# Transformer block: causal ALiBi attention, layer norms and a gated feed-forward

A Trainium2 kernel in raw Bass, and a series of changes to it. Each change is traced through the code, then its result is given.

The kernel loops over batches and, within a batch, over four sets of four heads, each set divided into 16 places at which the tensor and vector engines issue their share of the work. The tensor engine passes projections, transposes and score blocks to the vector engine through the three banks of `v_ring`, counted by `v_filled` and `v_freed`, and passes exponent inputs to the scalar engine through the three banks of `a_ring`. Row maxima are taken ahead of their set by `max_unit`, stored in `row_max`, transposed and loaded into `q_stack`, so that the score product already has the maximum subtracted. Products with the values accumulate in `pv_bank`, and feed-forward products accumulate in `ffn_bank` between the attention steps. All order between engines comes from hand-placed semaphores; at the start `idle_products` multiplies a constant buffer into `ffn_bank`, and that output is thrown away.

## The inputs

The reference program's inputs, by name, type and shape:

~~~text
L0_attn_x: float32 [4, 512, 128]
L0_attn_w_attn: float32 [128, 384]
L0_attn_b_attn: float32 [384]
L0_attn_w_proj: float32 [128, 128]
L0_attn_b_proj: float32 [128]
L0_ffn_gate_w: float32 [8, 128]
L0_ffn_gate_b: float32 [8]
L0_ffn_rms_w: float32 [8]
L0_ffn_w1: float32 [8, 128, 256]
L0_ffn_b1: float32 [8, 256]
L0_ffn_w2: float32 [8, 256, 128]
L0_ffn_b2: float32 [8, 128]
~~~

## The kernel

This version passes the check below. Parts that the changes do not touch are left out, as marked.

~~~python
from contextlib import ExitStack
from concourse import mybir
ALU = mybir.AluOpType
ACT = mybir.ActivationFunctionType
AX = mybir.AxisListType
F32 = mybir.dt.float32
F32R = mybir.dt.float32r
BF16 = mybir.dt.bfloat16
I32 = mybir.dt.int32
P = 128
QUADS = 4
QR = P // QUADS
TERMS = 3
MASKED = -3.0e38
MASKED_SCORE = -1.0e30
EPS_LN = 1e-5
EPS_F32 = 1.1920929e-07
EPS_GATE = 1e-6
RSQRT_GUESS = 0x5F3759DF
V_BANKS, A_BANKS = 3, 3
KINDS = 3
ROW_D, ROW_Q, CONST_TERM = 16, 4, 3
ALIBI_D, MAX_D = 4, 6
MAX_ROWS = MAX_D * ROW_D + CONST_TERM
C_IDENT, C_MASK, C_KEY, C_QUERY, C_QUAD = 0, 128, 640, 1152, 1156
PLACES = 16
EARLY_PLAN = {
    "max": (-1, 0, 2, 3, 4, 5, 6, 8, 8, 9, 11, 11), "take_max": (12,),
    "exp": (4, 4, 5, 6, 8, 8, 9, 11, 11, 13, 14, 14), "pv": (11, 15), "pv_last": (0,),
}
LATER_PLAN = {
    "max": (-1, -1, 2, 3, 4, 5, 6, 7, 8, 9, 10, 11), "take_max": (13,),
    "exp": (4, 5, 6, 7, 8, 9, 10, 10, 12, 13, 14, 15), "pv": (12, 15), "pv_last": (0,),
}
STAGES = {
    "y_low": (2, 14, 0), "y_high": (0, 4, 1), "y_norm": (0, 5, 1), "attention": (0, 7, 1),
    "z_norm": (0, 13, 1), "z": (0, 15, 1), "logits": (2, 4, 1), "route": (2, 13, 1), "gates": (3, 13, 1),
    "ffn": (1, 14, 2), "x_stats": (0, 15, -1), "x_norm": (1, 7, -1), "x": (1, 10, -1), "k": (1, 12, -1),
    "q": (1, 15, -1), "v": (1, 14, -1), "b2": (2, 15, 0),
}
SCALAR_STAGES = {
    "k_high": (1, 7, -1), "q_high": (1, 11, -1), "gates": (3, 1, 1),
}
TILES = (5, 1, 5, 5)
LAST_TILES = (2, 2, 4)
FFN1_AT = (1, 1, 2, 2, 4)
FFN2_AT = (4, 7, 9, 11, 14)
FFN_TAIL_AT, LOGITS_TAIL_AT = 4, 8
def due(stages, b, s, k, batches):
    return [(name, b - behind) for name, (step, place, behind) in stages.items()
            if (s, k) == (step, place) and 0 <= b - behind < batches]
def block_kernel(nc, x, w_attn, w_proj, w1, w2, columns, rows, consts, out):
    B, T, C = x.shape
    H = 16
    D = C // H
    NT = w2.shape[1]
    E = (columns.shape[1] - NT - 2) // 2
    TB = T // P
    SETS = H // QUADS
    UNITS = KINDS * QUADS
    HB = 6
    Q_LOADS = 16 * TERMS
    K_LOADS = 16 * 2
    K_LOW_LOADS = 16
    assert C == P and T == 512 and D == 8 and NT == 16
    MAX_BLOCKS = [[3], [2, 0], [1]]
    KEY_BLOCKS = [[0], [1, 3], [2]]
    KIND_AT = [0, 512, 1024]
    PCOLS = 1280
    with ExitStack() as ctx:
        def sb(name, shape, dt=F32):
            return ctx.enter_context(nc.sbuf_tensor(name, shape, dt))
        def bank(name):
            return ctx.enter_context(nc.psum_tensor(name, [P, 512], F32))
        def sem(name):
            return ctx.enter_context(nc.semaphore(name))
        cst = sb("cst", [P, C_QUAD + QUADS])
        ident = cst[:, C_IDENT:C_IDENT + P]
        zeros = sb("zeros", [P, T])
        ident_bf = sb("ident_bf", [P, P], BF16)
        score_mask = sb("score_mask", [P, P], BF16)
        w_attn_sb = sb("w_attn_sb", [P, 3 * C])
        w_attn_hi = sb("w_attn_hi", [P, 3 * C], F32R)
        w_attn_lo = sb("w_attn_lo", [P, 3 * C], F32R)
        w_proj_sb = sb("w_proj_sb", [P, C])
        w1_hi = sb("w1_hi", [P, NT * P], F32R)
        w1_lo = sb("w1_lo", [P, NT * P], F32R)
        w2_sb = sb("w2_sb", [P, NT, C])
        cols_sb = sb("cols_sb", [P, 2 * E + NT + 2])
        gate_sb = cols_sb[:, 0:E]
        b2_cols = cols_sb[:, E:2 * E]
        b1_cols = cols_sb[:, 2 * E:2 * E + NT]
        bq = cols_sb[:, 2 * E + NT:2 * E + NT + 1]
        bk = cols_sb[:, 2 * E + NT + 1:2 * E + NT + 2]
        gate_parts = sb("gate_parts", [P, 2 * E], F32R)
        rows_sb = sb("rows_sb", [P, 2 * C + 2 * E])
        bv_rows = rows_sb[:, 0:C]
        b_proj_rows = rows_sb[:, C:2 * C]
        gate_b_rows = rows_sb[:, 2 * C:2 * C + E]
        rms_rows = rows_sb[:, 2 * C + E:2 * C + 2 * E]
        b2_sum = sb("b2_sum", [P, 1])
        x_in = sb("x_in", [P, TB, C])
        stats1 = sb("stats1", [P, TB, 6])
        mv1 = sb("mv1", [P, TB, 2])
        rstd1 = sb("rstd1", [P, TB])
        xn = sb("xn", [P, TB, C])
        xT_hi = sb("xT_hi", [P, T], F32R)
        xT_lo = sb("xT_lo", [P, T], F32R)
        q_full = sb("q_full", [P, T])
        k_full = sb("k_full", [P, T])
        q_hi = sb("q_hi", [P, T], F32R)
        q_lo = sb("q_lo", [P, T], F32R)
        k_hi = sb("k_hi", [P, T], F32R)
        k_lo = sb("k_lo", [P, T], F32R)
        q_stack = [sb(f"q_stack{i}", [P, SETS, T], F32R) for i in range(2)]
        k_stack = sb("k_stack", [P, SETS, QUADS, T], F32R)
        v_ones = [sb(f"v_ones{i}", [P, TB, SETS, QUADS, QR]) for i in range(2)]
        row_max = sb("row_max", [P, 2, TB * QUADS])
        unused = sb("unused", [P, V_BANKS, T], BF16)
        m_hi = sb("m_hi", [TB * QUADS, P], F32R)
        m_lo = sb("m_lo", [TB * QUADS, P], F32R)
        probs = sb("probs", [P, 2, QUADS, PCOLS])
        y_raw = sb("y_raw", [P, 2, T])
        rden = sb("rden", [P, 2, TB * QUADS, 2])
        y_norm = sb("y_norm", [P, TB * C])
        yT = sb("yT", [P, T])
        x_res = sb("x_res", [P, TB, C])
        xb_res = sb("xb_res", [P, TB, C])
        x2 = [sb(f"x2_{i}", [P, TB, C]) for i in range(2)]
        stats2 = sb("stats2", [P, TB, 6])
        mv2 = sb("mv2", [P, TB, 2])
        rstd2 = sb("rstd2", [P, TB])
        z = sb("z", [P, TB, C])
        zT_hi = sb("zT_hi", [P, T], F32R)
        zT_lo = sb("zT_lo", [P, T], F32R)
        var = sb("var", [P, 2, TB])
        mean_square = sb("mean_square", [P, TB])
        inverse_rms = sb("inverse_rms", [P, TB])
        lg = sb("lg", [P, TB, E])
        lg2 = sb("lg2", [P, TB, E])
        lge = sb("lge", [P, TB, E])
        rt = sb("rt", [P, 4, TB])
        gate = [sb(f"gate{i}", [P, TB]) for i in range(2)]
        hidden = sb("hidden", [P, HB, T])
        w1_sb = hidden[:, 0:NT * P // T, :].rearrange("p n t -> p (n t)")
        ffn_T = sb("ffn_T", [P, T])
        result = sb("result", [P, TB, C])
        v_ring = [bank(f"v_ring{i}") for i in range(V_BANKS)]
        a_ring = [bank(f"a_ring{i}") for i in range(A_BANKS)]
        pv_bank = bank("pv_bank")
        ffn_bank = bank("ffn_bank")
        x_loaded = sem("x_loaded")
        cst_loaded = sem("cst_loaded")
        mask_loaded = sem("mask_loaded")
        ident_set = sem("ident_set")
        warm_set = sem("warm_set")
        wa_loaded = sem("wa_loaded")
        rows_loaded = sem("rows_loaded")
        wp_loaded = sem("wp_loaded")
        w1_loaded = sem("w1_loaded")
        w2_loaded = sem("w2_loaded")
        xres_loaded = sem("xres_loaded")
        q_loaded = sem("q_loaded")
        k_loaded = [[sem(f"k_loaded{half}{q}") for q in range(QUADS)] for half in range(2)]
        k_low_loaded = [[sem(f"k_low_loaded{half}{q}") for q in range(QUADS)] for half in range(2)]
        m_loaded = sem("m_loaded")
        stored = sem("stored")
        wa_split = sem("wa_split")
        w1_split = sem("w1_split")
        v_const = sem("v_const")
        zeros_set = sem("zeros_set")
        mask_ready = sem("mask_ready")
        q_const = sem("q_const")
        k_const = sem("k_const")
        v_filled = sem("v_filled")
        v_freed = sem("v_freed")
        e_filled = sem("e_filled")
        e_freed = sem("e_freed")
        g_filled = sem("g_filled")
        g_freed = sem("g_freed")
        dve_step = sem("dve_step")
        xn_ready = sem("xn_ready")
        xT_ready = sem("xT_ready")
        q_ready = sem("q_ready")
        k_ready = sem("k_ready")
        q_split = sem("q_split")
        k_split = sem("k_split")
        pool_step = sem("pool_step")
        v_ready = sem("v_ready")
        max_ready = sem("max_ready")
        m_ready = sem("m_ready")
        pv_done = sem("pv_done")
        pv_evacuated = sem("pv_evacuated")
        y_norm_ready = sem("y_norm_ready")
        yT_ready = sem("yT_ready")
        xb_ready = sem("xb_ready")
        x_stats_ready = sem("x_stats_ready")
        z_stats_ready = sem("z_stats_ready")
        x_rstd_ready = sem("x_rstd_ready")
        z_rstd_ready = sem("z_rstd_ready")
        square_ready = sem("square_ready")
        logits_normed = sem("logits_normed")
        z_ready = sem("z_ready")
        zT_ready = sem("zT_ready")
        x2_ready = sem("x2_ready")
        gate_in = sem("gate_in")
        gate_exp = sem("gate_exp")
        ffn2_done = sem("ffn2_done")
        b2_ready = sem("b2_ready")
        ffn_evacuated = sem("ffn_evacuated")
        result_ready = sem("result_ready")
        x_view = x.rearrange("b (n p) c -> b p n c", p=P)
        out_view = out.rearrange("b (n p) c -> b p n c", p=P)
        def q_count(b):
            return Q_LOADS * b + 16 * max(0, b - 2)
        def next_set(b, s):
            return (b, s + 1) if s < SETS - 1 else (b + 1, 0)
        def plan(n):
            return EARLY_PLAN if n <= SETS else LATER_PLAN
        def planned(b, s, k, what):
            return [unit for unit, place in enumerate(plan(SETS * b + s)[what]) if place == k]
        def maxima_due(n, k):
            units = []
            for ahead in (1, 2):
                for unit, place in enumerate(plan(n + ahead - 1)["max"]):
                    at = place if (n + ahead) % SETS else max(place, 0)
                    if at == k - PLACES * (ahead - 1) and n + ahead < SETS * B:
                        units.append(((n + ahead) // SETS, (n + ahead) % SETS, unit))
            return units
# ... lines 230 to 236 left out
        def send_k(queue, part, half, g, q, loaded):
            rows = QR * q + half * QR // 2
            queue.dma_start(k_stack[ROW_Q * q + g::ROW_D, 2 * half:2 * half + 2, q, :].bitcast(F32),
                            part[rows:rows + QR // 2, :].bitcast(F32)).then_inc(loaded, 16)
        def inverse_sqrt(engine, settle, y, src, scale, eps, v, t, fused=False):
# ... lines 242 to 255 left out
        def _(sp):
            def load_x(b):
                if b >= 1:
                    sp.wait_ge(xn_ready, b)
                sp.dma_start(x_in[:], x_view[b]).then_inc(x_loaded, 16)
            def load_residual(b):
                if b >= 1:
                    sp.wait_ge(xb_ready, b)
                sp.dma_start(x_res[:], x_view[b]).then_inc(xres_loaded, 16)
            def load_q(b):
                if b >= 2:
                    sp.wait_ge(e_filled, UNITS * SETS * (b - 1))
                    sp.dma_start(q_stack[b % 2][MAX_ROWS:MAX_ROWS + 2 * ROW_D - CONST_TERM:ROW_Q, :, :].bitcast(F32),
                                 zeros[0:2 * QUADS * SETS, :]).then_inc(q_loaded, 16)
                if b < 2:
                    sp.wait_ge(q_const, SETS * (b + 1))
                for g, part in ((0, 0), (1, 0), (2, 1)):
                    sp.wait_ge(q_split, 2 * b + part + 1)
                    sp.dma_start(q_stack[b % 2][g::ROW_Q, :, :].bitcast(F32),
                                 (q_hi, q_lo)[part][:].bitcast(F32)).then_inc(q_loaded, 16)
            def load_k(b, half, quads=range(QUADS)):
                if b == 0:
                    sp.wait_ge(k_const, QUADS * (half + 1))
                else:
                    sp.wait_ge(e_filled, UNITS * (SETS * (b - 1) + 2 * half + 2))
                sp.wait_ge(k_split, 2 * b + 1)
                for q in quads:
                    for g in (0, 2):
                        send_k(sp, k_hi, half, g, q, k_loaded[half][q])
            def load_max(b, s):
                sp.wait_ge(m_ready, SETS * b + s + 1)
                for r, part in ((MAX_ROWS, m_hi), (MAX_ROWS + ROW_D, m_lo)):
                    sp.dma_start(q_stack[b % 2][r:r + ROW_D - CONST_TERM:ROW_Q, s, :].bitcast(F32),
                                 part[:].bitcast(F32)).then_inc(m_loaded, 16)
            def store(b):
                sp.wait_ge(result_ready, b + 1)
                sp.dma_start(out_view[b], result[:]).then_inc(stored, 16)
# ... lines 293 to 326 left out
        def _(pool):
            def split(src, hi, lo, done, step):
                pool.tensor_copy(hi, src).then_inc(done, 1)
                pool.wait_ge(done, step + 1)
                pool.tensor_tensor(lo, src, hi.bitcast(F32), ALU.subtract).then_inc(done, 1)
# ... lines 332 to 340 left out
            def set_ones(tile, e):
                slots = tile[:].rearrange("p n (s e) q i -> p (n s) e q i", e=2)[:, :, e, :, :]
                pool.memset(slots[:, :, :, 16 + 8 * e:24 + 8 * e], 1.0).then_inc(v_const, 1)
            def load_k_low(b, half):
                if b == 0:
                    pool.wait_ge(k_const, QUADS * (half + 1))
                else:
                    pool.wait_ge(e_filled, UNITS * (SETS * (b - 1) + 2 * half + 2))
                pool.wait_ge(k_split, 2 * b + 2)
                for q in range(QUADS):
                    send_k(pool, k_lo, half, 1, q, k_low_loaded[half][q])
            steps = [0]
            def settle(ins):
                steps[0] += 1
                ins.then_inc(pool_step, 1)
                pool.wait_ge(pool_step, steps[0])
            def x_rstd(b):
                pool.wait_ge(x_stats_ready, b + 1)
                inverse_sqrt(pool, settle, rstd1[:], mv1[:, :, 1], 1.0, EPS_LN, var[:, 0, :], var[:, 1, :])
                pool.sem_inc(x_rstd_ready, 1)
            def z_rstd(b):
                pool.wait_ge(z_stats_ready, b + 1)
                inverse_sqrt(pool, settle, rstd2[:], mv2[:, :, 1], 1.0, EPS_LN, var[:, 0, :], var[:, 1, :])
                pool.sem_inc(z_rstd_ready, 1)
            def norm_logits(b):
                pool.wait_ge(square_ready, b + 1)
                inverse_sqrt(pool, settle, inverse_rms[:], mean_square[:], 1.0 / E, EPS_F32, var[:, 0, :], var[:, 1, :])
                settle(pool.tensor_tensor(lg2[:], lg[:], inverse_rms[:].unsqueeze(2).to_broadcast([P, TB, E]), ALU.mult))
                pool.tensor_tensor(lg[:], lg2[:], rms_rows.unsqueeze(1).to_broadcast([P, TB, E]),
                                   ALU.mult).then_inc(logits_normed, 1)
# ... lines 371 to 418 left out
        def _(act):
            uses = [0]
            def a_bank():
                uses[0] += 1
                return a_ring[(uses[0] - 1) % A_BANKS]
            def exp_unit(b, s, kind, q):
                n = SETS * b + s
                unit = UNITS * n + QUADS * kind + q
                act.wait_ge(e_filled, unit + 1)
                if n >= 2 and kind == 0 and q == 0:
                    act.wait_ge(pv_done, n - 1)
                cols = 128 * sum(TB - j for j in KEY_BLOCKS[kind])
                act.activation(probs[:, n % 2, q, KIND_AT[kind]:KIND_AT[kind] + cols],
                               a_bank()[:, 0:cols], ACT.Exp).then_inc(e_freed, 1)
            def evacuate_pv(b, half):
                act.wait_ge(pv_done, SETS * b + 2 * half + 2)
                if b >= 1:
                    act.wait_ge(y_norm_ready, 2 * (b - 1) + half + 1)
                act.activation(y_raw[:, half, :], pv_bank[:], ACT.Copy).then_inc(pv_evacuated, 1)
# ... lines 438 to 447 left out
            def evacuate_ffn(b):
# ... lines 449 to 451 left out
                else:
                    act.wait_ge(result_ready, b)
                act.activation(ffn_T[:], ffn_bank[:], ACT.Identity, bias=b2_sum[:, 0:1]).then_inc(ffn_evacuated, 1)
            def gate_exponentials(b):
                act.wait_ge(gate_in, b + 1)
                act.activation(lge[:], lg2[:], ACT.Exp, scale=2.0).then_inc(gate_exp, 1)
# ... lines 458 to 466 left out
            def q_constants(i):
                for s in range(SETS):
                    act.activation(q_stack[i][:, s, :], zeros[:], ACT.Identity,
                                   bias=cst[:, C_QUERY + s:C_QUERY + s + 1]).then_inc(q_const, 1)
            def k_constants(half):
                for q in range(QUADS):
                    act.activation(k_stack[:, 2 * half:2 * half + 2, q, :],
                                   cst[:, C_KEY:C_KEY + T].unsqueeze(1).to_broadcast([P, 2, T]),
                                   ACT.Copy, scale=cst[:, C_QUAD + q:C_QUAD + q + 1]).then_inc(k_const, 1)
# ... lines 476 to 489 left out
            for b in range(B):
                for s in range(SETS):
# ... lines 492 to 500 left out
                    if s == 2:
                        evacuate_pv(b, 0)
                    for unit in range(UNITS):
                        exp_unit(b, s, unit // QUADS, unit % QUADS)
                        for stage, of in due(SCALAR_STAGES, b, s, unit, B):
                            if stage == "gates":
                                gate_exponentials(of)
                            if stage == "k_high" and of >= 1:
                                split_high(of, 0)
                            if stage == "q_high" and of >= 1:
                                split_high(of, 1)
            evacuate_pv(B - 1, 1)
            for m in range(sum(LAST_TILES), NT):
                gelu_tile(B - 2, m)
            for m in range(NT):
                gelu_tile(B - 1, m)
                if m == 1:
                    evacuate_ffn(B - 2)
                if m == NT - 3:
                    gate_exponentials(B - 1)
            evacuate_ffn(B - 1)
        @block.tensor
        def _(pe):
            uses = [0]
            a_uses = []
            def v_bank():
                n = uses[0]
                uses[0] += 1
                if n >= V_BANKS:
                    pe.wait_ge(v_freed, n - V_BANKS + 1)
                return v_ring[n % V_BANKS]
            def a_bank(freed, count):
                n = len(a_uses)
                a_uses.append((freed, count))
                if n >= A_BANKS:
                    pe.wait_ge(*a_uses[n - A_BANKS])
                return a_ring[n % A_BANKS]
            def split_product(dst, lhs, rhs):
                pe.matmul(dst, lhs[0], rhs[0], start=True, stop=False)
                pe.matmul(dst, lhs[0], rhs[1], start=False, stop=False)
                return pe.matmul(dst, lhs[1], rhs[0], start=False, stop=True)
            def idle_products(count):
                for _ in range(count):
                    pe.matmul(ffn_bank[:], unused[:, 0, 0:P], unused[:, 0, :], start=True, stop=True)
            def transpose_x(b):
                pe.wait_ge(xn_ready, b + 1)
                if b == 0:
                    pe.wait_ge(ident_set, 1)
                dst = v_bank()
                for n in range(TB):
                    last = pe.transpose(dst[:, n * P:(n + 1) * P], xn[:, n, :], ident)
                last.then_inc(v_filled, 1)
            def project_qk(b, part):
                pe.wait_ge(xT_ready, b + 1)
                if b == 0:
                    pe.wait_ge(wa_split, 2)
                cols = slice(part * C, (part + 1) * C)
                dst = v_bank()
                split_product(dst[:], (w_attn_hi[:, cols], w_attn_lo[:, cols]),
                              (xT_hi[:], xT_lo[:])).then_inc(v_filled, 1)
            def project_v(b):
                cols = slice(2 * C, 3 * C)
                dst = v_bank()
                for n in range(TB):
                    tok = slice(n * P, (n + 1) * P)
                    last = split_product(dst[:, tok], (xT_hi[:, tok], xT_lo[:, tok]),
                                         (w_attn_hi[:, cols], w_attn_lo[:, cols]))
                last.then_inc(v_filled, 1)
            def max_unit(b, s, k):
                if k == 0 and b < 2 and s == 0:
                    pe.wait_ge(q_const, SETS * (b + 1))
                if k == 0 and b == 0 and s % 2 == 0:
                    pe.wait_ge(k_const, QUADS * (s // 2 + 1))
                if k == 0:
                    pe.wait_ge(q_loaded, q_count(b + 1))
                q, kind = k // KINDS, k % KINDS
                if kind == 0 and s % 2 == 0:
                    pe.wait_ge(k_loaded[s // 2][q], K_LOADS * (b + 1))
                    pe.wait_ge(k_low_loaded[s // 2][q], K_LOW_LOADS * (b + 1))
                dst = v_bank()
                at = 0
                for n in MAX_BLOCKS[kind]:
                    last = pe.matmul(dst[:, at:at + P * (n + 1)], q_stack[b % 2][:, s, n * P:(n + 1) * P],
                                     k_stack[:, s, q, 0:P * (n + 1)], start=True, stop=True)
                    at += P * (n + 1)
                last.then_inc(v_filled, 1)
            def transpose_max(b, s):
                n = SETS * b + s
                pe.wait_ge(max_ready, n + 1)
                dst = v_bank()
                pe.transpose(dst[0:TB * QUADS, 0:P], row_max[:, n % 2, :], ident).then_inc(v_filled, 1)
            def exp_unit(b, s, k):
                n = SETS * b + s
                kind, q = k // QUADS, k % QUADS
                if n == 0 and k == 0:
                    pe.wait_ge(mask_ready, 2)
                if k == 0:
                    pe.wait_ge(m_loaded, 32 * (n + 1))
                dst = a_bank(e_freed, UNITS * n + k + 1)
                at = 0
                for j in KEY_BLOCKS[kind]:
                    pe.matmul(dst[:, at:at + P * (TB - j)], k_stack[:, s, q, j * P:(j + 1) * P],
                              q_stack[b % 2][:, s, j * P:T], start=(at == 0), stop=False, skip_group_check=True)
                    at += P * (TB - j)
                blocks = len(KEY_BLOCKS[kind])
                diagonal = dst[:].rearrange("p (a t) -> p a t", t=P)[:, 0::3, :][:, 0:blocks, :]
                pe.matmul(diagonal, ident_bf[:], score_mask[:].unsqueeze(1).to_broadcast([P, blocks, P]),
                          start=False, stop=True, skip_group_check=True).then_inc(e_filled, 1)
            def pv(b, s, kind):
                n = SETS * b + s
                pe.wait_ge(e_freed, UNITS * n + QUADS * (kind + 1))
                if kind == 0 and s == 0:
                    pe.wait_ge(v_ready, b + 1)
                    if b == 0:
                        pe.wait_ge(v_const, 2)
                    if b == 1:
                        pe.wait_ge(v_const, 4)
                if kind == 0 and s % 2 == 0 and n >= 2:
                    pe.wait_ge(pv_evacuated, n // 2)
                at = KIND_AT[kind]
                for j in KEY_BLOCKS[kind]:
                    cols = P * (TB - j)
                    for q in range(QUADS):
                        last = pe.matmul(pv_bank[QR * q:QR * (q + 1), j * P:T], v_ones[b % 2][:, j, s, q, :],
                                         probs[:, n % 2, q, at:at + cols],
                                         start=(s % 2 == 0 and j == 0), stop=(s % 2 == 1 and j == 2),
                                         tile_position=(0, QR * q), skip_group_check=True)
                    at += cols
                if kind == KINDS - 1:
                    last.then_inc(pv_done, 1)
            def transpose_y(b, half):
# ... lines 632 to 642 left out
            def project_y(b):
# ... lines 644 to 647 left out
                for n in range(TB):
                    last = pe.matmul(dst[:, n * P:(n + 1) * P], yT[:, n * P:(n + 1) * P], w_proj_sb[:],
                                     start=True, stop=True)
                last.then_inc(v_filled, 1)
            def transpose_z(b):
# ... lines 653 to 657 left out
            def logits(b):
# ... lines 659 to 662 left out
                for n in range(TB):
                    tok = slice(n * P, (n + 1) * P)
                    sums = dst[:, 2 * n * E:2 * (n + 1) * E]
                    pe.matmul(sums, zT_hi[:, tok], gate_parts[:], start=True, stop=False)
                    last = pe.matmul(sums, zT_lo[:, tok], gate_parts[:], start=False, stop=True)
                last.then_inc(v_filled, 1)
            def ffn1(b, m):
# ... lines 670 to 675 left out
            def ffn2(b, m):
# ... lines 677 to 680 left out
                if b >= 1 and m == 0:
                    pe.wait_ge(ffn_evacuated, b)
                pe.matmul(ffn_bank[:], w2_sb[:, m, :], hidden[:, n % HB, :], start=(m == 0),
                          stop=(m == NT - 1)).then_inc(ffn2_done, 1)
            def transpose_ffn(b):
                pe.wait_ge(ffn_evacuated, b + 1)
                dst = v_bank()
                for n in range(TB):
                    last = pe.transpose(dst[:, n * P:(n + 1) * P], ffn_T[:, n * P:(n + 1) * P], ident)
                last.then_inc(v_filled, 1)
            def side(b, s, k):
                for stage, of in due(STAGES, b, s, k, B):
                    if stage == "y_low":
                        transpose_y(of, 0)
                    if stage == "y_high":
                        transpose_y(of, 1)
                    if stage == "y_norm":
                        transpose_y_norm(of)
                    if stage == "attention":
                        project_y(of)
                    if stage == "z":
                        transpose_z(of)
                    if stage == "logits":
                        logits(of)
                    if stage == "ffn":
                        transpose_ffn(of)
                    if stage == "x":
                        transpose_x(of)
                    if stage == "q":
                        project_qk(of, 0)
                    if stage == "k":
                        project_qk(of, 1)
                    if stage == "v":
                        project_v(of)
                fb, tiles = chunk(b, s)
                for m, at in zip(tiles, FFN1_AT):
                    if k == at:
                        ffn1(fb, m)
                for m, at in zip(tiles, FFN2_AT):
                    if k == at:
                        ffn2(fb, m)
            pe.wait_ge(warm_set, 1)
            idle_products(18)
            transpose_x(0)
            idle_products(3)
            project_qk(0, 1)
            project_qk(0, 0)
            project_v(0)
            idle_products(12)
            for k in range(UNITS):
                max_unit(0, 0, k)
            transpose_max(0, 0)
            for k in range(PLACES):
                for unit in maxima_due(-1, k):
                    if unit[1] == 1:
                        max_unit(*unit)
            for b in range(B):
                for s in range(SETS):
                    n = SETS * b + s
                    for k in range(PLACES):
                        side(b, s, k)
                        for unit in maxima_due(SETS * b + s, k):
                            max_unit(*unit)
                        if planned(b, s, k, "take_max") and next_set(b, s)[0] < B:
                            transpose_max(*next_set(b, s))
                        for unit in planned(b, s, k, "exp"):
                            exp_unit(b, s, unit)
                        for kind in planned(b, s, k, "pv"):
                            pv(b, s, kind)
                        if planned(b, s, k, "pv_last") and n >= 1:
                            pv((n - 1) // SETS, (n - 1) % SETS, KINDS - 1)
            pv(B - 1, SETS - 1, KINDS - 1)
            tiles = range(sum(LAST_TILES), NT)
            for i, m in enumerate(tiles):
                ffn1(B - 2, m)
                if i >= 2:
                    ffn2(B - 2, m - 2)
                if i == 1:
                    transpose_y(B - 1, 1)
                if i == 2:
                    transpose_y_norm(B - 1)
                if i == 3:
                    project_y(B - 1)
            ffn2(B - 2, NT - 2)
            transpose_z(B - 1)
            ffn2(B - 2, NT - 1)
            for m in range(NT + 2):
                if m < NT:
                    ffn1(B - 1, m)
                if m == FFN_TAIL_AT:
                    transpose_ffn(B - 2)
                if m >= 2:
                    ffn2(B - 1, m - 2)
                if m == LOGITS_TAIL_AT:
                    logits(B - 1)
            transpose_ffn(B - 1)
        @block.vector
        def _(dve):
            uses = [0]
            steps = [0]
            def v_bank():
                uses[0] += 1
                dve.wait_ge(v_filled, uses[0])
                return v_ring[(uses[0] - 1) % V_BANKS]
            def settle(ins):
                steps[0] += 1
                ins.then_inc(dve_step, 1)
                dve.wait_ge(dve_step, steps[0])
            def split(src, hi, lo, freed, ready):
                settle(dve.tensor_copy(hi, src))
                settle(dve.tensor_tensor(lo, src, hi.bitcast(F32), ALU.subtract))
                dve.sem_inc(freed, 1)
                dve.sem_inc(ready, 1)
# ... lines 794 to 800 left out
            def normalise(src, mv, rstd, dst, ready):
                for n in range(TB):
                    ins = dve.tensor_scalar(dst[:, n, :], src[:, n, :], mv[:, n, 0:1], rstd[:, n:n + 1],
                                            ALU.subtract, ALU.mult)
                ins.then_inc(ready, 1)
            def take_x(b):
                dve.wait_ge(x_loaded, 16 * (b + 1))
                if b >= 1:
                    dve.wait_ge(xn_ready, b)
                statistics(x_in, stats1, mv1, x_stats_ready)
            def root_x():
                dve.wait_ge(x_stats_ready, 1)
                inverse_sqrt(dve, settle, rstd1[:], mv1[:, :, 1], 1.0, EPS_LN, rt[:, 0, :], rt[:, 1, :], fused=True)
                dve.sem_inc(x_rstd_ready, 1)
            def root_z(b):
                dve.wait_ge(z_stats_ready, b + 1)
                inverse_sqrt(dve, settle, rstd2[:], mv2[:, :, 1], 1.0, EPS_LN, rt[:, 0, :], rt[:, 1, :], fused=True)
                dve.sem_inc(z_rstd_ready, 1)
            def normalise_x(b):
                dve.wait_ge(x_stats_ready, b + 1)
                dve.wait_ge(x_rstd_ready, b + 1)
                if b >= 1:
                    dve.wait_ge(xT_ready, b)
                normalise(x_in, mv1, rstd1, xn, xn_ready)
            def normalise_z(b):
                dve.wait_ge(z_stats_ready, b + 1)
                dve.wait_ge(z_rstd_ready, b + 1)
                normalise(x2[b % 2], mv2, rstd2, z, z_ready)
            def take_xT(b):
                bank_ = v_bank()
                split(bank_[:], xT_hi[:], xT_lo[:], v_freed, xT_ready)
# ... lines 832 to 840 left out
            def split_q_low():
                dve.wait_ge(q_split, 1)
                dve.tensor_tensor(q_lo[:], q_full[:], q_hi[:].bitcast(F32), ALU.subtract).then_inc(q_split, 1)
            def take_k(b):
                bank_ = v_bank()
                if b == 0:
                    dve.wait_ge(rows_loaded, 32)
                else:
                    dve.wait_ge(k_split, 2 * b)
                settle(dve.tensor_scalar(k_full[:], bank_[:], bk, None, ALU.add))
                dve.sem_inc(v_freed, 1)
                dve.sem_inc(k_ready, 1)
            def take_v(b):
                bank_ = v_bank()
                if b < 2:
                    dve.wait_ge(v_const, 2 * (b + 1))
                else:
                    dve.wait_ge(pv_done, SETS * (b - 1))
                for s in range(SETS):
                    at = 8 * (s % 2)
                    src = bank_[:].rearrange("p (n q s i) -> p n q s i", n=TB, q=QUADS, s=SETS)[:, :, :, s, :]
                    bias = bv_rows.rearrange("p (a q s i) -> p a q s i", a=1, q=QUADS, s=SETS)[:, :, :, s, :]
                    ins = dve.tensor_tensor(v_ones[b % 2][:, :, s, :, at:at + D], src,
                                            bias.to_broadcast([P, TB, QUADS, D]), ALU.add)
                settle(ins)
                dve.sem_inc(v_freed, 1)
                dve.sem_inc(v_ready, 1)
            def max_unit(b, s, k):
                n = SETS * b + s
                q, kind = k // KINDS, k % KINDS
                bank_ = v_bank()
                at = 0
                for t in MAX_BLOCKS[kind]:
                    cols = P * (t + 1)
                    ins = dve.tensor_tensor_reduce(unused[:, (uses[0] - 1) % V_BANKS, at:at + cols],
                                                   bank_[:, at:at + cols],
                                                   cst[:, C_MASK + T - cols:C_MASK + T], 1.0, MASKED,
                                                   ALU.add, ALU.max,
                                                   row_max[:, n % 2, q * TB + t:q * TB + t + 1])
                    at += cols
                ins.then_inc(v_freed, 1)
                if k == UNITS - 1:
                    dve.wait_ge(v_freed, uses[0])
                    dve.sem_inc(max_ready, 1)
# ... lines 885 to 904 left out
            def take_yT(b):
                bank_ = v_bank()
                settle(dve.tensor_copy(yT[:], bank_[:]))
                dve.sem_inc(v_freed, 1)
                dve.sem_inc(yT_ready, 1)
# ... lines 910 to 916 left out
            def take_zT(b):
                bank_ = v_bank()
                if b >= 1:
                    dve.wait_ge(g_filled, NT * b)
                split(bank_[:], zT_hi[:], zT_lo[:], v_freed, zT_ready)
# ... lines 922 to 930 left out
            def route(b):
                dve.wait_ge(logits_normed, b + 1)
                settle(dve.tensor_reduce(rt[:, 3, :], lg[:], AX.X, ALU.max))
                dve.tensor_tensor(lg2[:], lg[:], rt[:, 3, :].unsqueeze(2).to_broadcast([P, TB, E]),
                                  ALU.subtract).then_inc(gate_in, 1)
# ... lines 936 to 947 left out
                    ins = dve.scalar_tensor_tensor(out=result[:, n, :], in0=bank_[:, n * P:(n + 1) * P],
                                                   scalar=gate[b % 2][:, n:n + 1], in1=x2[b % 2][:, n, :],
                                                   op0=ALU.mult, op1=ALU.add)
                settle(ins)
                dve.sem_inc(v_freed, 1)
                dve.sem_inc(result_ready, 1)
            def side(b, s, k):
                for stage, of in due(STAGES, b, s, k, B):
                    if stage == "y_low":
                        take_y(of, 0)
                    if stage == "y_high":
                        take_y(of, 1)
                    if stage == "y_norm":
                        take_yT(of)
                    if stage == "attention":
                        take_attention(of)
                    if stage == "z_norm":
                        normalise_z(of)
                    if stage == "z":
                        take_zT(of)
                    if stage == "logits":
                        take_logits(of)
                    if stage == "route":
                        route(of)
                    if stage == "gates":
                        take_gates(of)
                    if stage == "ffn":
                        take_ffn(of)
                    if stage == "b2" and of == 0:
                        dve.tensor_reduce(b2_sum[:], b2_cols, AX.X, ALU.add).then_inc(b2_ready, 1)
                    if stage == "x_stats":
                        take_x(of)
                    if stage == "x_norm":
                        normalise_x(of)
                    if stage == "x":
                        take_xT(of)
                    if stage == "q":
                        take_q(of)
                    if stage == "k":
                        take_k(of)
                    if stage == "v":
                        take_v(of)
            dve.memset(unused[:, 0, :], 1.0).then_inc(warm_set, 1)
            take_x(0)
            root_x()
            normalise_x(0)
            take_xT(0)
            take_k(0)
            take_q(0)
            split_q_low()
            take_v(0)
            dve.wait_ge(mask_loaded, 16)
            for k in range(UNITS):
                max_unit(0, 0, k)
            take_max(0, 0)
            for k in range(PLACES):
                for unit in maxima_due(-1, k):
                    if unit[1] == 1:
                        max_unit(*unit)
            for b in range(B):
                for s in range(SETS):
                    for k in range(PLACES):
                        side(b, s, k)
                        for unit in maxima_due(SETS * b + s, k):
                            max_unit(*unit)
                        if planned(b, s, k, "take_max") and next_set(b, s)[0] < B:
                            take_max(*next_set(b, s))
            take_y(B - 1, 1)
            take_yT(B - 1)
            take_attention(B - 1)
            root_z(B - 1)
            normalise_z(B - 1)
            take_zT(B - 1)
            take_ffn(B - 2)
            take_logits(B - 1)
            route(B - 1)
            take_gates(B - 1)
            take_ffn(B - 1)
def constants(H, T):
    import numpy as np
    SETS = H // QUADS
    c = np.zeros((P, C_QUAD + QUADS), np.float32)
    c[:, C_IDENT:C_IDENT + P] = np.eye(P)
    c[:, C_MASK + T - P:C_MASK + T] = np.where(np.arange(P)[None, :] > np.arange(P)[:, None], MASKED, 0.0)
    slopes = (2.0 ** (-(8.0 / H) * np.arange(1, H + 1))).astype(np.float32)
# ... lines 1033 to 1043 left out
def qk_order(a):
    import numpy as np
    q, k, v = np.split(a.reshape(-1, 3 * P), 3, 1)
    q = q.reshape(-1, QUADS, 4, 8).transpose(0, 3, 1, 2)
    k = k.reshape(-1, QUADS, 2, 2, 8).swapaxes(-1, -2)
    return np.concatenate([q.reshape(-1, P), k.reshape(-1, P), v], 1).reshape(a.shape)
def kernel(**inputs):
# ... lines 1051 to 1055 left out
    E, C, F = w1.shape
# ... lines 1057 to 1071 left out
    args = [nc.dram_tensor(name, v.shape, mybir.dt.from_np(v.dtype), kind="ExternalInput").ap()
            for name, v in arrays.items()]
    args.append(nc.dram_tensor("out", x.shape, F32, kind="ExternalOutput").ap())
# ... lines 1075 to 1078 left out
~~~

## The check

Each version is built for the chip and then run in the instruction-level simulator with its race detector on. The run must end, and the outputs must be finite and agree with the reference within bounds. A version can fail by a data race (a PSUM bank conflict among them), a semaphore race, a deadlock, NaN or inf, wrong values, a read of memory that it has not written, or a refusal by the build. The simulator fills memory that was never written with NaN and refuses most reads of bytes that still belong to an earlier tile.

## Change 1, to the kernel above

~~~diff
--- before.py
+++ after.py
@@ -117,6 +117,7 @@
         v_ones = [sb(f"v_ones{i}", [P, TB, SETS, QUADS, QR]) for i in range(2)]
         row_max = sb("row_max", [P, 2, TB * QUADS])
         unused = sb("unused", [P, V_BANKS, T], BF16)
+        warm = sb("warm", [P, T], BF16)
         m_hi = sb("m_hi", [TB * QUADS, P], F32R)
         m_lo = sb("m_lo", [TB * QUADS, P], F32R)
         probs = sb("probs", [P, 2, QUADS, PCOLS])
@@ -541,7 +542,7 @@
                 return pe.matmul(dst, lhs[1], rhs[0], start=False, stop=True)
             def idle_products(count):
                 for _ in range(count):
-                    pe.matmul(ffn_bank[:], unused[:, 0, 0:P], unused[:, 0, :], start=True, stop=True)
+                    pe.matmul(ffn_bank[:], warm[:, 0:P], warm[:], start=True, stop=True)
             def transpose_x(b):
                 pe.wait_ge(xn_ready, b + 1)
                 if b == 0:
@@ -987,7 +988,7 @@
                         take_k(of)
                     if stage == "v":
                         take_v(of)
-            dve.memset(unused[:, 0, :], 1.0).then_inc(warm_set, 1)
+            dve.memset(warm[:], 1.0).then_inc(warm_set, 1)
             take_x(0)
             root_x()
             normalise_x(0)
~~~

The change adds a bf16 buffer `warm`, makes it the operand of `idle_products`, and points the opening memset at it instead of `unused[:, 0, :]`. Two things are to be checked: whether the memset signalled by `warm_set` covers all that `idle_products` reads, and whether no remaining instruction reads `unused` before something has written it.

`dve.memset(warm[:], 1.0)` writes all 512 bf16 columns of `warm` on 128 partitions. An idle product reads `warm[:, 0:P]`, columns 0 to 127, as its stationary operand and `warm[:]`, all 512 columns, as its moving operand. Both lie inside what the memset writes.

The increment of `warm_set` is attached to the memset itself, and `pe.wait_ge(warm_set, 1)` stands before `idle_products(18)`. The groups of 3 and 12 follow on the same queue behind that wait. No later printed line writes `warm`, so 33 products read a finished, constant buffer.

`unused` had one reader in the printed code, the matmul in `idle_products`, and that operand is now `warm`. What remains is the output operand of `tensor_tensor_reduce` in the vector engine's `max_unit`, which writes slot `(uses[0] - 1) % V_BANKS`. The useful result of that instruction goes to `row_max`; the elementwise output in `unused` is not consumed. A buffer that is only written needs no initial value, and the removed memset leaves no reader without data.

Verdict: it passes the check.

Result: the version passed the check.

## Change 2, to the kernel above

~~~diff
--- before.py
+++ after.py
@@ -39,13 +39,14 @@
     "q": (1, 15, -1), "v": (1, 14, -1), "b2": (2, 15, 0),
 }
 SCALAR_STAGES = {
-    "k_high": (1, 7, -1), "q_high": (1, 11, -1), "gates": (3, 1, 1),
+    "k_high": (1, 7, -1), "q_high": (1, 9, -1), "gates": (3, 1, 1),
 }
 TILES = (5, 1, 5, 5)
 LAST_TILES = (2, 2, 4)
 FFN1_AT = (1, 1, 2, 2, 4)
 FFN2_AT = (4, 7, 9, 11, 14)
 FFN_TAIL_AT, LOGITS_TAIL_AT = 4, 8
+SPLIT_TILES, SPLIT_RING, FFN2_LAG = 14, 4, 3
 def due(stages, b, s, k, batches):
     return [(name, b - behind) for name, (step, place, behind) in stages.items()
             if (s, k) == (step, place) and 0 <= b - behind < batches]
~~~

The change moves the `q_high` scalar stage from place 11 to place 9 of step 1 and defines three constants, `SPLIT_TILES`, `SPLIT_RING` and `FFN2_LAG`. Two things are to be checked: whether the work leading to `q_ready` can finish without the exponentials that now follow `split_high(of, 1)`, and whether `q_hi` is rewritten only after the earlier batch's loads from it are complete.

On the scalar engine units 10 and 11 of step 1 now follow `split_high(of, 1)`. `q_ready` needs `project_qk(of, 0)`, which the tensor engine reaches in `side` at place 15. Ahead of that it issues unit 10, and in `EARLY_PLAN` unit 11, at place 14; they take the `a_ring` banks of units 7 and 8, already freed. `pv` of kind 1 stands after `side` and asks for eight units, and kind 2 comes in the next step. On the vector engine `take_v(of)` asks `pv_done` only for earlier batches' sets. No printed wait on this path needs unit 10 or 11.

`load_q` adds 48 to `q_loaded` per batch, and 16 more from batch 2 on, so `q_count(b + 1)` is the full total through batch b. The tensor engine's `max_unit` waits for it at `k == 0`, ahead of that set's exponent products. The scalar engine's unit 9 has waited for `e_filled` from one of those products, so every load from `q_hi` has landed when the split runs. No printed line reads the three constants.

Verdict: it passes the check.

Result: the version passed the check.

## Change 3, to the kernel above

This one passes the check and is taken as given; a later change starts from it.

~~~diff
--- before.py
+++ after.py
@@ -114,6 +114,10 @@
         k_lo = sb("k_lo", [P, T], F32R)
         q_stack = [sb(f"q_stack{i}", [P, SETS, T], F32R) for i in range(2)]
         k_stack = sb("k_stack", [P, SETS, QUADS, T], F32R)
+        w2_hi = k_stack[:, 0, :, :].rearrange("p q t -> p (q t)")
+        w2_lo = k_stack[:, 1, :, :].rearrange("p q t -> p (q t)")
+        hidden_hi = k_stack[:, 2, :, :]
+        hidden_lo = k_stack[:, 3, :, :]
         v_ones = [sb(f"v_ones{i}", [P, TB, SETS, QUADS, QR]) for i in range(2)]
         row_max = sb("row_max", [P, 2, TB * QUADS])
         unused = sb("unused", [P, V_BANKS, T], BF16)
~~~

## Change 4, on top of change 3

~~~diff
--- before.py
+++ after.py
@@ -57,7 +57,10 @@
     E = (columns.shape[1] - NT - 2) // 2
     TB = T // P
     SETS = H // QUADS
-    UNITS = KINDS * QUADS
+    KIND_UNITS = [[(0,), (1,), (2,), (3,)], [(0,), (1,), (2,), (3,)], [(0, 1), (2, 3)]]
+    EXP_UNITS = [(kind, quads) for kind in range(KINDS) for quads in KIND_UNITS[kind]]
+    KIND_END = [4, 8, 10]
+    UNITS = len(EXP_UNITS)
     HB = 6
     Q_LOADS = 16 * TERMS
     K_LOADS = 16 * 2
@@ -171,6 +174,8 @@
         stored = sem("stored")
         wa_split = sem("wa_split")
         w1_split = sem("w1_split")
+        w2_split = sem("w2_split")
+        hidden_split = sem("hidden_split")
         v_const = sem("v_const")
         zeros_set = sem("zeros_set")
         mask_ready = sem("mask_ready")
~~~

The change computes `UNITS` as the length of a new list `EXP_UNITS`, and adds `KIND_UNITS`, `KIND_END` and the semaphores `w2_split` and `hidden_split`. Two things are to be checked: whether `UNITS` equals the increments that each set's `exp_unit` calls give `e_filled` and `e_freed`, and whether the `max_unit` loops over `range(UNITS)` fill all of `row_max` before `max_ready`.

`EXP_UNITS` holds 4 + 4 + 2 entries, so `UNITS` becomes 10. The tensor engine's exponent units come from the plans, whose `"exp"` tuples keep 12 entries, so `e_filled` rises by 12 a set. The scalar engine loops over `range(UNITS)` and adds 10 to `e_freed`. The counts disagree. This fault lies behind the first `exp_unit`, which waits for `m_loaded` at 32, so the maxima of set 0 come first.

The opening loops issue `max_unit(0, 0, k)` for k from 0 to 9 on both engines. With `q, kind = k // KINDS, k % KINDS`, unit 9 is quad 3, kind 0, and writes column 3 * 4 + 3 = 15 of `row_max`. Units 10 and 11 would write columns 14, 12 and 13, and they are not issued. Yet the vector engine adds to `max_ready` at `k == UNITS - 1`, which is 9.

`transpose_max(0, 0)` then reads all 16 columns. It is ring use 4 + 10 = 14, bank 14 % 3 = 2. Three unwritten columns become three rows of 128, so 384 of 2048 elements in `v_ring2` are NaN.

Verdict: it produces NaN or inf.

Result: the version produced NaN or inf.

~~~text
NonfiniteError: v_ring2 has 384 nan elements, 18.75%
~~~

## Change 5, on top of change 1

~~~diff
--- before.py
+++ after.py
@@ -727,14 +727,17 @@
             project_qk(0, 1)
             project_qk(0, 0)
             project_v(0)
-            idle_products(12)
+            idle_products(29)
             for k in range(UNITS):
                 max_unit(0, 0, k)
+                if k >= V_BANKS:
+                    idle_products(1)
             transpose_max(0, 0)
             for k in range(PLACES):
                 for unit in maxima_due(-1, k):
                     if unit[1] == 1:
                         max_unit(*unit)
+                        idle_products(4)
             for b in range(B):
                 for s in range(SETS):
                     n = SETS * b + s
@@ -988,7 +991,7 @@
                         take_k(of)
                     if stage == "v":
                         take_v(of)
-            dve.memset(warm[:], 1.0).then_inc(warm_set, 1)
+            dve.memset(unused[:, 0, :], 1.0).then_inc(warm_set, 1)
             take_x(0)
             root_x()
             normalise_x(0)
~~~

The change adds idle products before and between the first `max_unit` calls, and points the opening memset at `unused[:, 0, :]` while `idle_products` keeps `warm` as its operand. Two things are to be checked: whether every idle write to `ffn_bank` precedes the first `ffn2` product there, and whether `warm` is written before `idle_products` first reads it.

Every call of `idle_products`, including the groups of 29, 1 and 4, stands before `for b in range(B):` on the tensor engine's queue, and every `ffn2` call stands in that loop or after it. The Trainium skill's page "TensorE: Matmul & The Clock Gate" gives matmuls completion in program order. `ffn2` also opens the bank with `start=(m == 0)` over all 512 columns, so the idle output is gone before it counts.

`idle_products` reads `warm[:, 0:P]` and `warm[:]`. The only printed line that wrote `warm` was the opening memset, and that line now writes `unused[:, 0, :]`. It still increments `warm_set`, so `pe.wait_ge(warm_set, 1)` passes and reports a buffer that nobody has filled.

The first matmul of `idle_products(18)`, ahead of all the added products, therefore reads `warm` with no write before it, which the check refuses. On a chip the operand would be leftover bytes and the product would be overwritten, so the output would not suffer; the broken rule is the simulator's.

Verdict: it reads memory that it has not written, or goes out of bounds.

Result: the version read memory that it had not written, or went out of bounds.

~~~text
RuntimeError: Attempt to read data for sbuf tensor warm (id: 41) accessed memory that's uninitialized
~~~

## Change 6, to the kernel above

~~~diff
--- before.py
+++ after.py
@@ -726,9 +726,11 @@
             project_qk(0, 1)
             project_qk(0, 0)
             project_v(0)
-            idle_products(12)
+            idle_products(29)
             for k in range(UNITS):
                 max_unit(0, 0, k)
+                if k >= V_BANKS:
+                    idle_products(1)
             transpose_max(0, 0)
             for k in range(PLACES):
                 for unit in maxima_due(-1, k):
~~~

The change raises the idle products after `project_v(0)` from 12 to 29 and issues one more after each opening `max_unit` from `k = V_BANKS` on. Two things are to be checked: whether the added products leave `ffn_bank` to `ffn2` as it was, and whether each idle read of `unused[:, 0, :]` is ordered against the vector engine's `max_unit` writes to that slice.

The added products write `ffn_bank[:]` from the opening part of the tensor engine's program, and `ffn2` is reached only in or after `for b in range(B):`. By the Trainium skill's page "TensorE: Matmul & The Clock Gate", matmuls complete in program order. The first `ffn2` product has `start=(m == 0)` true and covers the whole bank, so nothing of the idle output survives.

On the vector engine `max_unit` writes slot `(uses[0] - 1) % V_BANKS` of `unused`. Ring uses 0 to 3 belong to the transpose and the three projections, so units 0, 1 and 2 write slots 1, 2 and 0. Unit 2 starts once `v_filled` reaches 7, a count that its own matmul supplies after the 29 idle products; those reads are ordered.

The next idle product follows unit 3, use 7. Its last wait is `v_freed` at 5, which covers four opening buffers and unit 0. Unit 2's write to slot 0 is reported only at 7, and the product reads that slot without waiting for it. This is a data race, though a chip would discard the value read.

Verdict: it fails with a data race.

Result: the version failed with a data race.

~~~text
RaceCondition: Single-core race (core 0)
READ(unused) without proper synchronization with prior op WRITE(unused) which is DVE instruction #40, but this READ is only synchronized with DVE instructions through #35.
Prior Instruction I-3766 : DVE TENSOR_TENSOR_REDUCE_ADD_MAX wait:S[v_filled]>=7 out=[dt.bfloat16@unused_set:[[1536, 128], [1, 256]], dt.float32@row_max_set+1:[[32, 128], [1, 1]]] in=[dt.float32@v_ring0_set:[[512, 128], [1, 256]], dt.float32@cst_set+384:[[1160, 128], [1, 256]], -300000000000000000000000000000000000000, 1] isa_opcode=174 verify=True op_name=TENSOR_TENSOR_REDUCE_ADD_MAX rd1_en=True subdim=0 shape=CustomDveShape.TTSS imm2=0.0 row=1 perf_max=0 stateful=False 
[cut]
~~~
